# A change to a kernel

A Trainium2 kernel in raw Bass. Each change is traced through the code before it is run; then its result is given, and at the end why.

## The inputs

The reference program's inputs, by name, type and shape:

~~~text
x: float32 [625, 768]
src: int32 [10000]
dst: int32 [10000]
edge_type_34: int32 [10000]
edge_type_8: int32 [10000]
L0_gnn_W1: float32 [8, 768, 768]
L0_gnn_root1: float32 [768, 768]
L0_gnn_b1: float32 [768]
L0_gnn_W2: float32 [8, 768, 768]
L0_gnn_root2: float32 [768, 768]
L0_gnn_b2: float32 [768]
L1_gnn_W_rel: float32 [34, 768, 768]
L1_gnn_W_root: float32 [768, 768]
L1_gnn_b_rgcn: float32 [768]
L1_gnn_W_gcn: float32 [768, 768]
L1_gnn_b_gcn: float32 [768]
L2_gnn_W1: float32 [768, 768]
L2_gnn_a_src1: float32 [8, 96]
L2_gnn_a_dst1: float32 [8, 96]
L2_gnn_b1: float32 [768]
L2_gnn_W2: float32 [768, 768]
L2_gnn_a_src2: float32 [1, 768]
L2_gnn_a_dst2: float32 [1, 768]
L2_gnn_b2: float32 [768]
L3_gnn_W: float32 [64, 64]
L3_gnn_attn_l: float32 [1, 12, 64]
L3_gnn_attn_r: float32 [1, 12, 64]
L3_gnn_W_res: float32 [64, 64]
~~~

## The kernel

This version passes the check below. Parts that the changes do not touch are left out, as marked.

~~~python
from contextlib import ExitStack
import concourse.bass as bass
from concourse import mybir
ALU = mybir.AluOpType
ACT = mybir.ActivationFunctionType
AX = mybir.AxisListType
F32 = mybir.dt.float32
F32R = mybir.dt.float32r
F16 = mybir.dt.float16
I32 = mybir.dt.int32
P = 128
N, D, E = 625, 768, 10000
NG = -(-N // P)
NP = NG * P
LAST = N - (NG - 1) * P
KT = D // P
HALF = D // 2
EP, EC = 125, 80
NT = 84
R0, R1 = 8, 34
# ... lines 21 to 23 left out
TC = 2
TO = NG - TC
NVB = 8
NV = -(-(E // 171) // NVB) * NVB
GB = 6
RB = 8
MB = 4
GU = 2 * GB
CW = NP // 2
EPS = 1e-5
ds = bass.ds
def gnn_kernel(nc, a, out):
    ctx = ExitStack()
    with ctx:
        def sb(name, shape, dt=F32):
            return ctx.enter_context(nc.sbuf_tensor(name, shape, dt))
        def sem(name):
            return ctx.enter_context(nc.semaphore(name))
# ... lines 42 to 45 left out
        w_hi = sb("w_hi", [P, 2, KT, HALF], F32R)
        w_lo = sb("w_lo", [P, 2, KT, HALF], F32R)
        R = sb("R", [P, NG, 780])
# ... lines 49 to 52 left out
        raw = arena[:, 0:4608].rearrange("p (b k n) -> p b k n", b=2, k=KT)
        ust = arena[:, 4608:6528].rearrange("p (g n) -> p g n", g=NG)
        gat = arena[:, 6528:6528 + GB * D].rearrange("p (b n) -> p b n", b=GB)
# ... lines 56 to 66 left out
        onehot = sb("onehot", [P, MB, P])
# ... lines 68 to 80 left out
        oh_r = gat.rearrange("p b n -> p (b n)").bitcast(F16)[:, 0:NT * (R0 + R1)].rearrange("p (t n) -> p t n", t=NT)
        ctw = counts[0:R1, 1].rearrange("p g n -> p (g n)")
        has, rank, key, urow = (ctw[:, NP * i:NP * (i + 1)] for i in range(4))
        ov_f = ctw[0:1, NP * 4:NP * 4 + 4 * TO * R1].rearrange("p (a b) -> p a b", a=4)
        ov_cmp = gat[0:1].rearrange("p b n -> p (b n)").bitcast(F16)[:, 0:NV * TO * R1].rearrange("p (a b) -> p a b", a=NV)
        src_rows = h[:, 0:2 * TC, :]
        hc = [[t[:].rearrange("p k n -> p (k n)")[:, KT * TC * P * i:KT * TC * P * (i + 1)].rearrange("p (k n) -> p k n", k=KT)
# ... lines 88 to 96 stand in the diff
            for d in shape[1:]:
                n *= d
            t = R[:].rearrange("p g n -> p (g n)")[0:shape[0], at[0]:at[0] + n]
            at[0] += n
# ... lines 101 to 139 left out
        keyT = sb("keyT", [P, NG, R1])
        lidx = sb("lidx", [P, TC * R1], I32)
        vidx = sb("vidx", [P, 1], I32)
        urow_g = sb("urow_g", [P, GU])
        ubase = sb("ubase", [P, 2])
        nid = sb("nid", [P, NG], F16)
        ov = sb("ov", [1, 2, NV + 1], I32)
        kinv = sb("kinv", [P, NG, 64])
        ident = sb("ident", [P, P])
        iota = sb("iota", [P, P + 2])
        iota16 = sb("iota16", [P, NP + 1], F16)
# ... lines 151 to 168 left out
        ps = ctx.enter_context(nc.psum_tensor("ps", [P, 8, 512], F32))
# ... lines 170 to 173 left out
        h_d = nc.dram_tensor("h_d", [NP, D], F32, kind="Internal").ap()
        kinv_d = nc.dram_tensor("kinv_d", [NP, R0 + R1], F32, kind="Internal").ap()
        rows_d = nc.dram_tensor("rows_d", [3, 2 * H3, NP], F32, kind="Internal").ap()
        S = {n: sem(n) for n in (
            "x_in edges_in dve_nop w64_in consts vec_ok ln_var ln_std ln_h hT_tp hT_hi hT_lo "
            "w_hi w_lo steps evac pool_idx pool_nop msg_oh agg_pe acc_out "
            "srt_rs srt_ps srt_rhs srt_mm srt_tab cnt_oh cnt_pe k_inv kinv_st w_pr w_done "
            "key_ok key_tp ov_ok urow_st urow_ok u_zero l_oh l_pe l_ix h_st hc_tp hc_hi hc_lo "
            "v_in v_hi v_lo v_mm v_ev "
            "c_oh c_pe ct_tp ct_cp deg_ok deg_sq gcn_y gcn_mm gcn_ev x_ok ln_c ln_cc ct_ln cl_hi "
            "elu_v elu_m elu_e bd_z bd_tp bd_ok ft_mm ft_ev chain out_st").split()}
        w_in = [sem("w_in0"), sem("w_in1")]
# ... lines 186 to 192 stand in the diff
        A = [{m: sem(f"{m}_{n}") for m in ("al_ok row_tp row_cp row_st rs0 rd0 mx mx_ok cl_ok c_ok z_ok l_ok p_ok o_mm o_ev"
                                           + (" rs1 rd1 o_cp o_tp o_r" if n != 1 else "")).split()} for n in range(3)]
        FT_BANK = (0, 4, 6)
        HEADS = ((H2, C2), (1, D), (H3, C3))
# ... lines 197 to 199 left out
        Q_GCN = Q_L1 + 2 * (R1 + 1)
        Q_G1, Q_G2 = Q_GCN + 2, Q_GCN + 4
        Q_END = Q_G2 + 2
        Q_REL = Q_L1 + 2
        S_REL = NG * Q_REL
# ... lines 205 to 216 left out
            return [R1 // 2 * k + r for r in sides_at(R1 // 2, i)]
        ZR = 288
        ZN = 2 * 2 * (R0 - 1)
        assert ZN * ZR >= UMAIN - R0 * NP
# ... lines 221 to 229 stand in the diff
            return psf[:, ds(512 * g, 512)] if c0 == 0 else psf[:, ds(512 * NG + 256 * g, 256)]
        @block.sync
        def _(sp):
            sp.dma_start(x[:, 0:NG - 1, :], a["x"][0:(NG - 1) * P, :].rearrange("(g p) d -> p g d", p=P)).then_inc(S["x_in"], 16)
# ... lines 234 to 240 left out
            def load(it, o, src):
                sp.wait_ge(S["w_lo"], o + 2 * it + 1)
                sp.dma_start(raw[:, o % 2], src).then_inc(w_in[o % 2], 16)
            def halves(w, hf):
                return w[:, hf * HALF:(hf + 1) * HALF].rearrange("(k p) n -> p k n", p=P)
            def rel(w, r, hf):
                return w[ds(r, 1), :, hf * HALF:(hf + 1) * HALF].rearrange("r (k p) n -> p (r k) n", p=P)
            def store(it, o, r, hf):
                for g in range(NG):
                    sp.wait_ge(S["evac"], 5 * (o + 2 * it) + g + 3)
                    sp.dma_start(U[ds(r * NP + g * P, P), hf * HALF:(hf + 1) * HALF], ust[:, g, :]).then_inc(u_st[g], 16)
            def phase(Wr, root, o, nr, after):
                def pair(it):
                    for j in range(2):
                        load(it, o + 2 + j, rel(Wr, it + 1, j))
                        store(it, o + j, it, j)
                        f = 2 * it + j + (0 if o == Q_C1 else ZN // 2)
                        sp.dma_start(U[ds(f * ZR + R0 * NP, ZR), :].rearrange("r (c n) -> (r c) n", n=256).rearrange("(t p) n -> p t n", p=96),
                                     z16[0:96].bitcast(F32).unsqueeze(1).to_broadcast([96, ZR * D // 256 // 96, 256])
                                     ).then_inc(S["u_zero"], 16)
# ... lines 261 to 280 left out
            def vector(name, v):
# ... lines 282 to 288 left out
                sp.dma_start(vec[:, v % 2, :], src.partition_broadcast(P)).then_inc(v_in[v % 2], 16)
# ... lines 290 to 299 left out
            sp.dma_start(h_d.rearrange("(g p) d -> p g d", p=P), h[:]).then_inc(S["h_st"], 16)
            Wr = a["L1_gnn_W_rel"]
            sp.wait_ge(S["u_zero"], 16 * ZN)
            def store_rel(it, j):
                for g in range(TC):
                    sp.wait_ge(S["evac"], S_REL + 2 * TC * it + TC * j + g + 3)
                    sp.dma_start(U[ds(it * (TC * P) + UMAIN + g * P, P), j * HALF:(j + 1) * HALF],
# ... lines 307 to 325 stand in the diff
            vector("L1_gnn_b_gcn", 3)
            for k in range(2):
                load(0, Q_G1 + k, halves(a["L2_gnn_W1"], k))
            def spread(row, j, buf, done):
                sp.dma_start(buf[:, j, :], row.rearrange("o n -> (o n)").partition_broadcast(P)).then_inc(done, 16)
            def attention(n, v, bias):
# ... lines 332 to 341 left out
                def pair(it):
                    for j in range(2):
                        sp.wait_ge(s["row_cp"], 2 * (2 * it + j) + 2)
                        spread(rows_d[n, ds(2 * it + j + 2, 1), :], j, rowS, s[f"rs{j}"])
                    for j in range(2):
                        sp.wait_ge(s["z_ok"], 5 * (2 * it + j) + 5)
                        spread(rows_d[n, ds(2 * it + j + 2 + H, 1), :], j, rowD, s[f"rd{j}"])
# ... lines 349 to 368 left out
        def _(pool):
            pool.memset(x[:, NG - 1, :], 0.0).then_inc(S["consts"], 1)
            pool.memset(ident[:], 0.0).then_inc(S["consts"], 1)
# ... lines 372 to 376 left out
            pool.iota(nid[:], [[P, NG]], base=0, channel_multiplier=1, allow_small_or_imprecise_dtypes=True).then_inc(S["consts"], 1)
# ... lines 378 to 386 left out
            pool.iota(iota16[:], [[1, NP + 1]], base=0, channel_multiplier=0, allow_small_or_imprecise_dtypes=True).then_inc(S["consts"], 1)
            pool.iota(iota128[:], [[P, EC]], base=0, channel_multiplier=0, allow_small_or_imprecise_dtypes=True).then_inc(S["consts"], 1)
            def indices(table, it, j, k):
                pool.tensor_copy(ixb[:, j:j + GB], ix[:, table, ds(GU * it + j, GB)]).then_inc(S["pool_idx"], 1)
                pool.wait_ge(S["pool_idx"], NT // GB * k + 2 * it + j // GB + 1)
                pool.sem_inc(S["pool_nop"], 1)
            def gathers(phase):
                table = (0, 0, 3)[phase]
                for t in range(NT):
                    pool.wait_ge(S["agg_pe"], NT * phase + t + 1)
                    b = (NT * phase + t) % RB
                    pool.indirect_dma_start(out=ring[:, b, :], out_offset=None, in_=U[0:NP * (R0, R0, R1)[phase], :],
                                            in_offset=bass.IndirectOffsetOnAxis(ap=ix[:, table, t:t + 1], axis=0)).then_inc(g_in[b], 16)
            pool.wait_ge(S["srt_tab"], 1)
            pool.wait_ge(S["kinv_st"], 16)
            with pool.Fori(0, NT // GU) as it:
                for j in range(GU):
# ... lines 404 to 406 left out
                    pool.indirect_dma_start(out=kgat[:, j, :], out_offset=None, in_=kinv_d,
                                            in_offset=bass.IndirectOffsetOnAxis(ap=ixb[:, j:j + 1], axis=0)).then_inc(k_in[j // GB], 16)
# ... lines 409 to 412 left out
            pool.wait_ge(S["ov_ok"], 1)
# ... lines 414 to 416 left out
            pool.wait_ge(S["l_ix"], 1)
            pool.wait_ge(S["h_st"], 16)
            pool.wait_ge(S["hT_tp"], 3 * KT)
# ... lines 420 to 423 left out
            for b in range(R1 // 2):
                for j in range(2):
                    pool.wait_ge(S["hc_tp"], 6 * b + 3 * j + 3)
                    for g in range(TC):
# ... lines 428 to 433 stand in the diff
                    if b >= 2:
                        pool.wait_ge(S["urow_ok"], b - 1)
                    for k in range(GB):
                        pool.indirect_dma_start(out=urow_g[:, GB * (b % 2) + k:GB * (b % 2) + k + 1], out_offset=None, in_=urow_d,
                                                in_offset=bass.IndirectOffsetOnAxis(ap=ix[:, 1, GB * b + k:GB * b + k + 1], axis=0)).then_inc(k_in[b % 2], 16)
# ... lines 439 to 450 stand in the diff
                pool.wait_ge(v_st[j], n_ov * 16 + 16)
                pool.sem_inc(S["pool_nop"], 1)
            gathers(2)
        @block.scalar
        def _(act):
            cp, rl = ACT.Copy, ACT.Relu
            def split(it, o):
                act.wait_ge(w_in[o % 2], 16 * (it + o // 2 + 1))
                act.wait_ge(S["steps"], 5 * (o + 2 * it) + 5)
                act.activation(w_hi[:, o % 2], raw[:, o % 2], cp).then_inc(S["w_hi"], 1)
            def evac(it, o, g, dst, stored):
                s = 5 * (o + 2 * it) + g
                act.wait_ge(S["steps"], s + 11)
                if stored is not None:
                    act.wait_ge(u_st[g], stored)
                act.activation(dst, ps[:, (o + g) % 2, 0:HALF] if len(dst.shape) == 2 else
                               ps[:, (o + g) % 2, 0:HALF].rearrange("p (h c) -> p h c", h=dst.shape[1]), cp).then_inc(S["evac"], 1)
# ... lines 468 to 470 left out
            def transpose(k, fn):
                for kt in range(KT):
                    act.wait_ge(S["hT_tp"], KT * k + kt + 1)
                    b = 2 * (kt % 2)
                    act.activation(hT_hi[:, kt, :], psf[:, 512 * b:512 * b + NP], fn).then_inc(S["hT_hi"], 1)
            def phase(o, nr, st):
                def pair(it, first=False):
                    for j in range(2):
                        split(it, o + j + 1)
                        for g in range(NG):
                            evac(it, o + j, g, ust[:, g, :], None if first and j == 0 else 16 * (st + 2 * it + j))
                lo = 0
                if st == 0:
                    pair(0, True)
                    lo = 1
                with act.Fori(lo, nr) as it:
                    pair(it)
                for j in range(2):
                    split(0, o + 2 * nr + j + 1)
                    for g in range(NG):
                        evac(0, o + 2 * nr + j, g, R[:, g, j * HALF:(j + 1) * HALF], None)
# ... lines 492 to 497 stand in the diff
                    for g in range(NG):
                        evac(0, o + j, g, R[:, g, j * HALF:(j + 1) * HALF], None)
                for i in range(3):
                    hc_part(0, 0, i)
                def pair(it, last):
                    for rr in range(2):
                        for j in range(2):
                            end = last and rr == 1
                            if not (end and j == 1):
# ... lines 507 to 512 stand in the diff
                                act.wait_ge(u_st[TC * j + g], 16 * (2 * it + rr + st))
                                act.activation(ust[:, TC * j + g, :], ps[:, g, 0:HALF], cp).then_inc(S["evac"], 1)
                                if TC * j + g < 3 and not end:
                                    hc_part(it + rr, 1 - rr, TC * j + g)
                with act.Fori(0, R1 // 2 - 1) as it:
                    pair(it, False)
                pair(R1 // 2 - 1, True)
                act.wait_ge(S["evac"], S_REL + 2 * TC * R1 + 2)
                for j in range(2):
                    for g in range(TC):
                        act.dma_start(U[(R1 - 1) * TC * P + UMAIN + g * P:(R1 - 1) * TC * P + UMAIN + (g + 1) * P, j * HALF:(j + 1) * HALF],
# ... lines 524 to 551 stand in the diff
            act.sem_inc(S["evac"], 2)
            for j in range(2):
                act.sem_inc(v_st[j], 16)
            ln(0)
            split(0, 0)
            transpose(0, rl)
            phase(Q_C1, R0, ST_C1)
            transpose(1, rl)
# ... lines 560 to 564 left out
            for s in range(NG):
                act.wait_ge(S["ct_tp"], s + 1)
                b = 4 + 2 * (s % 2)
                act.activation(CT[:, s, :], psf[:, 512 * b:512 * b + NP], cp).then_inc(S["ct_cp"], 1)
# ... lines 569 to 583 left out
            def logs(n):
                if n == 0:
                    act.wait_ge(S["ct_ln"], 1)
                for t in range(NG):
                    act.activation(cl_hi[:, t, :], CT[:, t, :], cp).then_inc(S["cl_hi"], 1)
            def rows(n):
                H, s = HEADS[n][0], A[n]
                act.wait_ge(s["row_tp"], 1)
                act.activation(alT[0:2 * H, :], psf[0:2 * H, 1024:1024 + NP], cp).then_inc(s["row_cp"], 1)
            def head_rows(n, it, j, part):
# ... lines 594 to 597 left out
                act.activation(mrow[0:2, j, c], ps[0:2, 7, 0:c.stop - c.start], cp).then_inc(s["row_cp"], 1)
            def tiles_(n, out_tile):
                H, s = HEADS[n][0], A[n]
                def z(it, i):
# ... lines 602 to 605 left out
                    act.activation(zt[:, t, :], rowD[:, j % 2, :], rl,
                                   bias=AL[n][:, t, 3, ds(2 * it + j, 1)], scale=0.8).then_inc(s["z_ok"], 1)
                def e(it, i):
# ... lines 609 to 611 left out
                    act.activation(out_tile(i % 2, i % NG), zt[:, i % NG, :], ACT.Exp,
                                   bias=AL[n][:, i % NG, 2, ds(2 * it + i // NG, 1)]).then_inc(s["p_ok"], 1)
                def sums_copy(hd):
# ... lines 615 to 617 left out
                    act.activation(oT[0:c + 1, :].rearrange("p (b n) -> p b n", b=2), ps[0:c + 1, 2:4, 0:NP // 2], cp).then_inc(s["o_cp"], 1)
# ... lines 619 to 662 left out
            for i in range(2 * NG):
# ... lines 664 to 666 left out
                if i < NG:
                    act.activation(R[:, g, :].rearrange("p (h c) -> p h c", c=C3 + 1)[:, :, 0:C3],
                                   src.rearrange("p (h c) -> p h c", c=C3), cp).then_inc(S["ft_ev"], 1)
                else:
                    act.activation(h[:, g, :], src, cp).then_inc(S["ft_ev"], 1)
# ... lines 672 to 678 left out
        def _(dve):
# ... lines 680 to 701 left out
            def transpose(k, relu):
                for kt in range(KT):
                    dve.wait_ge(S["hT_hi"], KT * k + kt + 1)
                    b = 2 * (kt % 2)
                    src, hi = psf[:, 512 * b:512 * b + NP], hT_hi[:, kt, :].bitcast(F32)
                    if relu:
                        dve.scalar_tensor_tensor(hT_lo[:, kt, :], src, 0.0, hi, ALU.max, ALU.subtract).then_inc(S["hT_lo"], 1)
                    else:
                        dve.tensor_tensor(hT_lo[:, kt, :], src, hi, ALU.subtract).then_inc(S["hT_lo"], 1)
            def split(it, o):
                dve.wait_ge(S["w_hi"], o + 2 * it + 1)
                dve.tensor_tensor(w_lo[:, o % 2], raw[:, o % 2], w_hi[:, o % 2].bitcast(F32), ALU.subtract).then_inc(S["w_lo"], 1)
# ... lines 714 to 798 left out
            def c_side(part):
                def side(it, stride, o):
# ... lines 801 to 806 left out
                    dve.tensor_scalar(oh_s[:, o % 2, 0:n], iota16[:, 1 + CW * part:1 + CW * part + n], tab[:, 0, ds(t, 1)],
                                      None, ALU.is_equal).then_inc(S["c_oh"], 1)
                return side
            def messages(ph):
                with dve.Fori(0, NT // GU) as it:
                    for o in range(GU):
# ... lines 813 to 815 left out
                        dve.tensor_scalar(onehot[:, b, :], iota[:, 1:P + 1], tab[:, 1, ds(t, 1)], wgt[:, ph // 2, ds(t, 1)],
                                          ALU.is_equal, ALU.mult).then_inc(S["msg_oh"], 1)
            def sources():
# ... lines 819 to 825 left out
                dve.sem_inc(S["key_ok"], 1)
                counts_out(0)
            def keys():
                dve.wait_ge(S["key_tp"], 1)
                dve.tensor_copy(keyT[:].rearrange("p t r -> p (t r)"), ps[:, 3, 0:NG * R1])
                for k in range(TO):
                    ins = dve.tensor_scalar(ov_f[:, 0, R1 * k:R1 * (k + 1)], ps[0:1, 3, NG * R1:(NG + 1) * R1], float((TC + k) * P), None, ALU.is_gt)
                link(ins)
            def further_list():
                link(dve.tensor_tensor_scan(ov_f[:, 1, :], ov_f[:, 0, :], ov_f[:, 0, :], 0.0, ALU.add, ALU.max))
                link(dve.tensor_tensor(ov_cmp, ov_f[:, 1, :].unsqueeze(1).to_broadcast([1, NV, TO * R1]),
                                       iota[0:1, 0:NV].unsqueeze(2).to_broadcast([1, NV, TO * R1]), ALU.is_le))
                place, rel = ov_f[:, 2, 0:NV], ov_f[:, 3, 0:NV]
                link(dve.tensor_reduce(rel, ov_cmp, AX.X, ALU.add))
# ... lines 840 to 846 stand in the diff
                dve.wait_ge(S["l_pe"], r + 1)
                for g in range(NG):
                    ins = dve.tensor_scalar(oh_l[:, b, g, :], iota16[:, 1:TC * P + 1], keyT[:, g, ds(r, 1)], None, ALU.is_equal)
                ins.then_inc(S["l_oh"], 1)
            def hc_part(it, j, i):
                dve.wait_ge(S["hc_hi"], 6 * it + 3 * j + i + 1)
                dve.scalar_tensor_tensor(hc[j][1][:, 2 * i:2 * i + 2, :], ps[:, 7, :].rearrange("p (k n) -> p k n", k=2), 0.0,
                                         hc[j][0][:, 2 * i:2 * i + 2, :].bitcast(F32), ALU.max, ALU.subtract).then_inc(S["hc_lo"], 1)
            def bias(o, v, j):
                if j == 0:
                    dve.wait_ge(v_in[v % 2], 16 * (v // 2 + 1))
# ... lines 858 to 865 stand in the diff
                    hc_part(0, 0, i)
                bias(o, v, 1).then_inc(S["vec_ok"], 1)
                dve.wait_ge(S["vec_ok"], v + 1)
                for t in range(LEAD):
                    side(0, stride, t)
                def pair(it, sides, last=False):
                    for rr in range(2):
                        for j in range(2):
                            end = last and rr == 1
# ... lines 875 to 880 stand in the diff
                                if sides:
                                    for t in sides_at(stride, TC * (2 * rr + j) + g, 4 * TC):
                                        if not (isinstance(it, int) and stride * it + t + LEAD >= NT):
                                            side(it, stride, t + LEAD)
                lo = (NT - LEAD) // stride
# ... lines 886 to 913 stand in the diff
                def ahead(it, t):
                    if not (isinstance(it, int) and stride * it + t + LEAD >= NT):
                        side(it, stride, t + LEAD)
                def pair(it, sides):
                    for j in range(2):
                        split(it, o + j + 1)
                        if sides:
                            for i in range(5 * j, 5 * j + 5):
                                for t in sides_at(stride, i):
                                    ahead(it, t)
                lo = 0
                if side:
# ... lines 926 to 943 left out
                    dve.wait_ge(S["l_pe"], R1 + 2)
                    dve.tensor_copy(lidx[:], ps[:, 7, 0:TC * R1]).then_inc(S["l_ix"], 1)
# ... lines 946 to 972 left out
            def counts_out(part):
                dve.wait_ge(S["c_pe"], NT * (part + 1) + 2)
                dve.tensor_copy(C[:, :, CW * part:CW * (part + 1)], ps[:, 2:2 + NG, 0:CW]).then_inc(S["acc_out"], 1)
            def sums_out(ph, into_x):
# ... lines 977 to 982 left out
                ins.then_inc(S["acc_out"], 1)
            dve.wait_ge(S["consts"], 14)
            dve.sem_inc(S["w_lo"], 2)
            dve.sem_inc(S["w_done"], 2)
            dve.sem_inc(S["hc_lo"], 1)
            dve.sem_inc(S["v_lo"], 2)
# ... lines 989 to 1001 left out
            dve.sem_inc(S["bd_ok"], 1)
# ... lines 1003 to 1009 left out
            dve.wait_ge(S["acc_out"], 3)
# ... lines 1011 to 1016 left out
            dve.wait_ge(S["acc_out"], 5)
            link(dve.tensor_reduce(deg[:], C, AX.X, ALU.add))
            link(dve.tensor_scalar(deg[:], deg[:], 1.0, None, ALU.add))
            dve.sem_inc(S["deg_ok"], 1)
# ... lines 1021 to 1028 left out
            dve.wait_ge(v_in[1], 32)
            dve.tensor_tensor(x[:], x[:], vec[:, 1, :].unsqueeze(1).to_broadcast([P, NG, D]), ALU.add).then_inc(S["vec_ok"], 1)
            dve.wait_ge(S["vec_ok"], 4)
            dve.wait_ge(S["evac"], 5 * (Q_GCN + 2) + 2)
# ... lines 1033 to 1128 left out
            def all_heads(n, put, steps, beside=None):
                H = HEADS[n][0]
                def pair(it, first, last):
                    for i in range(2 * NG):
                        logits(n, it, i)
                        if i % NG < 3 and not last:
                            maximum(n, it + 1, i // NG, ((0, 1), (2, 3), (4,))[i % NG])
                        if i == 3 and not first:
                            head_out(n, it - 1, 1, put, steps)
                        if i == NG + 3:
                            head_out(n, it, 0, put, steps)
# ... lines 1140 to 1219 left out
        def _(pe):
            def transpose(k, half_done=None):
                for kt in range(KT):
                    b = 2 * (kt % 2)
                    if half_done is not None and kt % (KT // 2) == 0:
                        pe.wait_ge(half_done, kt // (KT // 2) + 1)
                    if kt >= 2:
                        pe.wait_ge(S["hT_lo"], KT * k + kt - 1)
                    for g in range(NG):
                        ins = pe.transpose(psf[:, 512 * b + P * g:512 * b + P * (g + 1)], h[:, g, P * kt:P * (kt + 1)], ident[:])
                    ins.then_inc(S["hT_tp"], 1)
            def step(it, o, g):
                s = 5 * (o + 2 * it) + g
                if g == 0:
                    pe.wait_ge(S["w_lo"], o + 2 * it + 3)
                pe.wait_ge(S["evac"], s + 1)
                acc = ps[:, (o + g) % 2, 0:HALF]
                product(acc, (hT_hi, hT_lo), o % 2, slice(P * g, P * (g + 1))).then_inc(S["steps"], 1)
# ... lines 1238 to 1244 left out
            def clear(i, banks):
                if i:
                    pe.wait_ge(S["acc_out"], i)
# ... lines 1248 to 1251 left out
            def c_side(part):
                def side(it, stride, o):
# ... lines 1254 to 1260 left out
                    pe.matmul(bank(g, CW), oh_d[:, b, :], oh_s[:, b, 0:CW], start=False, stop=True, skip_group_check=True).then_inc(S["c_pe"], 1)
                return side
            def messages(ph, q, i):
                pe.wait_ge(S["evac"], 5 * q + 2)
# ... lines 1265 to 1289 left out
            def phase(o, nr, stride=0, side=None):
                def pair(it, sides):
                    for j in range(2):
                        for g in range(NG):
                            step(it, o + j, g)
                            if sides:
                                for t in sides_at(stride, 5 * j + g):
                                    if not (isinstance(it, int) and stride * it + t >= NT):
                                        side(it, stride, t)
# ... lines 1299 to 1313 left out
                if o == Q_C1:
                    pair(0, False)
                    def steps(k0, k1):
                        for k in range(k0, k1):
                            step(0, o + 2 + k // NG, k % NG)
# ... lines 1319 to 1337 left out
            def keys():
                pe.wait_ge(S["key_ok"], 1)
                pe.wait_ge(S["acc_out"], 2)
                for g in range(NG):
                    pe.transpose(ps[:, 3, R1 * g:R1 * (g + 1)], key[:, P * g:P * (g + 1)], ident[0:R1, 0:R1])
                pe.transpose(ps[0:1, 3, R1 * NG:R1 * (NG + 1)], rank[:, NP - 1:NP], ident[0:R1, 0:R1]).then_inc(S["key_tp"], 1)
                pe.matmul(ps[:, 7, :], z16[:, 0:P], z16[:], start=True, stop=True)
            def node_list(r, b):
                pe.wait_ge(S["l_oh"], r + 1)
                for k in range(TC):
                    for g in range(NG):
                        ins = pe.matmul(ps[:, 7, TC * r + k:TC * r + k + 1], oh_l[:, b, g, P * k:P * (k + 1)], nid[:, g:g + 1],
                                        start=False, stop=True, skip_group_check=True)
                ins.then_inc(S["l_pe"], 1)
            def product(acc, part, j, kt_rows):
                n = 0
                for kt in range(KT):
                    hi, lo = (t[:, kt, kt_rows] for t in part)
                    for l, r in ((hi, w_hi), (hi, w_lo), (lo, w_hi)):
# ... lines 1357 to 1362 stand in the diff
                        pe.wait_ge(hc_in[j], 16 * TC * it + 16 * TC)
                    pe.wait_ge(S["hc_lo"], 6 * it + 3 * j + i + 1)
                    for k in range(2):
                        kt = 2 * i + k
                        for g in range(TC):
                            ins = pe.transpose(ps[:, 7, P * (TC * k + g):P * (TC * k + g + 1)],
                                               src_rows[:, TC * j + g, P * kt:P * (kt + 1)], ident[:])
                    ins.then_inc(S["hc_tp"], 1)
                for j in range(2):
# ... lines 1372 to 1379 stand in the diff
                            for g in range(TC):
                                k = TC * (2 * rr + j) + g
                                if g == 0:
                                    pe.wait_ge(S["w_lo"], Q_REL + 4 * it + 2 * rr + j + 3)
                                if j + g == 0:
                                    pe.wait_ge(S["hc_lo"], 6 * it + 3 * rr + 4)
                                pe.wait_ge(S["evac"], S_REL + 4 * TC * it + k + 1)
# ... lines 1387 to 1392 stand in the diff
                lo = NT // stride
                with pe.Fori(0, lo) as it:
                    pair(it, True)
                with pe.Fori(lo, R1 // 2 - 1) as it:
                    pair(it, False)
                pair(R1 // 2 - 1, False, True)
# ... lines 1399 to 1425 stand in the diff
            pe.wait_ge(S["consts"], 14)
            pe.wait_ge(S["ln_h"], NG)
            transpose(0)
            pe.wait_ge(S["w64_in"], 64)
            for k in range(2):
                ins = pe.transpose(ps[:, 4, 64 * k:64 * k + 64], w64[:, k, :], ident[0:64, 0:64])
# ... lines 1432 to 1435 left out
            pe.wait_ge(S["hT_lo"], KT)
            phase(Q_C1, R0)
            messages(0, Q_C2, 0)
            pe.wait_ge(S["acc_out"], 1)
            transpose(1)
            pe.wait_ge(S["hT_lo"], 2 * KT)
            clear(1, range(2, 8))
            phase(Q_C2, R0, 18, c_side(0))
            pe.wait_ge(S["l_ix"], 1)
# ... lines 1445 to 1447 left out
            pe.wait_ge(S["hT_lo"], 3 * KT)
# ... lines 1449 to 1452 left out
            pe.wait_ge(S["acc_out"], 5)
# ... lines 1454 to 1461 left out
            pe.wait_ge(S["hT_lo"], 4 * KT)
# ... lines 1463 to 1467 left out
            for i in range(2 * NG):
# ... lines 1469 to 1474 left out
                pe.matmul(acc, ident[:], R[:, j, cols], start=False, stop=True).then_inc(S["gcn_mm"], 1)
            pe.wait_ge(S["ln_h"], 3 * NG)
            transpose(4)
            pe.wait_ge(S["hT_lo"], 5 * KT)
# ... lines 1479 to 1511 left out
            def tiles_(n):
                H, c = HEADS[n]
                s = A[n]
                for m, v in (("o_mm", 2), ("o_tp", 1), ("o_ev", 2)):
                    pe.sem_inc(s[m], v)
# ... lines 1517 to 1542 left out
            for n in range(3):
                pe.sem_inc(A[n]["p_ok"], 10)
# ... lines 1545 to 1550 left out
            pe.wait_ge(S["hT_lo"], 6 * KT)
# ... lines 1552 to 1607 left out
~~~

## The check

Each version is built for the chip and then run in the instruction-level simulator with its race detector on. The run must end, and the outputs must be finite and agree with the reference within bounds. A version can fail by a data race, a semaphore race, a deadlock, NaN or inf, wrong values, a read of memory that it has not written, or a refusal by the build. The simulator fills memory that was never written with NaN and refuses most reads of bytes that still belong to an earlier tile. The race detector takes semaphore waits and drains, with what follows from them, as order. Queue order serves between TensorE's matmuls and transposes, except in the row-tile case below; on another engine it does not order a compute instruction's write after an earlier compute instruction's read, whatever the distance. It also counts as data races, when nothing orders them, two engines on one PSUM bank and 32-partition quadrant, reads included; two matmuls from different row tiles of one tiling mode into one bank and quadrant; and two Pool instructions in which different Q7 cores both read or both write the same 16 partitions, the cores being counted from each operand's start partition. A wait on an engine's compute instruction covers its earlier compute instructions. Most reads of SBUF or PSUM bytes last written under another tensor's name are refused, padding included.

## Change 1, to the kernel above

~~~diff
--- before.py
+++ after.py
@@ -88,9 +88,9 @@
                for t in (hT_hi, hT_lo)] for i in range(2)]
         hv_hi, hv_lo = (t[:].rearrange("p k n -> p (k n)")[:, 0:KT * P].rearrange("p (k n) -> p k n", k=KT)
                         for t in (hT_hi, hT_lo))
-        ohl = gat.rearrange("p b n -> p (b n)").bitcast(F16)
+        oh_v = onehot[:].rearrange("p b n -> p (b n)").bitcast(F16)[:, 0:NG * P].rearrange("p (t n) -> p t n", t=NG)
+        raw_v = [gat.rearrange("p b n -> p (b n)").rearrange("p (b k n) -> p b k n", b=2, k=KT), raw]
         oh_l = h[:].rearrange("p g d -> p (g d)").bitcast(F16)[:, 0:2 * NG * TC * P].rearrange("p (b t n) -> p b t n", b=2, t=NG)
-        oh_v = ohl[:, 0:NG * P].rearrange("p (t n) -> p t n", t=NG)
         at = [0]
         def edge(shape, dt=F32):
             n = 1
@@ -186,7 +186,7 @@
         v_in = [sem("v_in0"), sem("v_in1")]
         u_st = [sem(f"u_st{g}") for g in range(NG)]
         hc_in = [sem("hc_in0"), sem("hc_in1")]
-        vw_in = [sem("vw_in0"), sem("vw_in1")]
+        vw_in = [[sem(f"vw_in{k}{j}") for j in range(2)] for k in range(2)]
         v_st = [sem(f"v_st{j}") for j in range(2)]
         k_in = [sem("k_in0"), sem("k_in1")]
         g_in = [sem(f"g_in{b}") for b in range(RB)]
@@ -221,9 +221,11 @@
         def each_further(eng, n_ov, steps):
             with eng.Fori(0, NV // NVB) as b:
                 with eng.If(b * NVB < n_ov):
-                    with eng.Fori(0, NVB) as i:
-                        with eng.If(b * NVB + i < n_ov):
-                            steps(b * NVB + i)
+                    with eng.Fori(0, NVB // 2) as i:
+                        for k in range(2):
+                            c = b * NVB + i * 2 + k
+                            with eng.If(c < n_ov):
+                                steps(c, k, b * (NVB // 2) + i)
         def sums(c0, g=None):
             if g is None:
                 return ps[:, 0:NG, :] if c0 == 0 else psf[:, 512 * NG:512 * NG + 256 * NG].rearrange("p (g n) -> p g n", g=NG)
@@ -307,19 +309,25 @@
                                  ust[:, TC * j + g, :]).then_inc(u_st[TC * j + g], 16)
             for j in range(2):
                 load(0, Q_REL + j, rel(Wr, 0, j))
+            sp.wait_ge(S["ov_ok"], 1)
+            n_ov = sp.value_load(ov[0:1, 0, NV:NV + 1], min_val=0, max_val=NV)
+            r_first = sp.value_load(ov[0:1, 0, 0:1], min_val=0, max_val=R1 - 1)
+            for j in range(2):
+                sp.dma_start(raw_v[0][:, j], rel(Wr, r_first, j)).then_inc(vw_in[0][j], 16)
             with sp.Fori(0, R1 - 1) as it:
                 for j in range(2):
                     load(it, Q_REL + 2 + j, rel(Wr, it + 1, j))
                     store_rel(it, j)
+            def further_w(c, k, q):
+                with sp.If(c + 1 < n_ov):
+                    r = sp.value_load(ov[0:1, 0, ds(c + 1, 1)], min_val=0, max_val=R1 - 1)
+                    for j in range(2):
+                        if k == 0:
+                            sp.wait_ge(S["w_lo"], Q_REL + 2 * R1 + 1 + j)
+                        sp.wait_ge(S["v_lo"], 2 * c + j + 1)
+                        sp.dma_start(raw_v[1 - k][:, j], rel(Wr, r, j)).then_inc(vw_in[1 - k][j], 16)
+            each_further(sp, n_ov, further_w)
             sp.wait_ge(S["w_lo"], Q_REL + 2 * R1 + 2)
-            sp.wait_ge(S["ov_ok"], 1)
-            n_ov = sp.value_load(ov[0:1, 0, NV:NV + 1], min_val=0, max_val=NV)
-            def further_w(c):
-                r = sp.value_load(ov[0:1, 0, ds(c, 1)], min_val=0, max_val=R1 - 1)
-                for j in range(2):
-                    sp.wait_ge(S["v_lo"], 2 * c + j + 1)
-                    sp.dma_start(raw[:, j], rel(Wr, r, j)).then_inc(vw_in[j], 16)
-            each_further(sp, n_ov, further_w)
             sp.wait_ge(S["v_lo"], n_ov * 2 + 2)
             for k in range(2):
                 load(0, Q_GCN + k, halves(a["L1_gnn_W_gcn"], k))
@@ -428,6 +436,10 @@
                         pool.indirect_dma_start(out=src_rows[:, TC * j + g, :], out_offset=None, in_=h_d,
                                                 in_offset=bass.IndirectOffsetOnAxis(ap=lidx[:, 2 * TC * b + TC * j + g:2 * TC * b + TC * j + g + 1],
                                                                                     axis=0)).then_inc(hc_in[j], 16)
+                if b == 0:
+                    pool.wait_ge(S["l_ix"], 2)
+                    pool.indirect_dma_start(out=h[:, 2 * TC, :], out_offset=None, in_=h_d,
+                                            in_offset=bass.IndirectOffsetOnAxis(ap=vidx[:], axis=0)).then_inc(S["v_in"], 16)
                 if 0 < b <= NT // GB:
                     urow_out(b - 1)
                 if b < NT // GB:
@@ -439,12 +451,14 @@
             pool.wait_ge(S["urow_ok"], NT // GB)
             pool.wait_ge(S["ov_ok"], 1)
             n_ov = pool.value_load(ov[0:1, 0, NV:NV + 1], min_val=0, max_val=NV)
-            def further_rows(c):
-                pool.wait_ge(S["l_ix"], c + 2)
-                pool.sem_inc(S["pool_nop"], 1)
-                pool.indirect_dma_start(out=h[:, 0, :], out_offset=None, in_=h_d,
-                                        in_offset=bass.IndirectOffsetOnAxis(ap=vidx[:], axis=0)).then_inc(S["v_in"], 16)
+            def further_rows(c, k, q):
+                with pool.If(c + 1 < n_ov):
+                    pool.wait_ge(S["l_ix"], c + 3)
+                    pool.sem_inc(S["pool_nop"], 1)
+                    pool.indirect_dma_start(out=h[:, 2 * TC, :], out_offset=None, in_=h_d,
+                                            in_offset=bass.IndirectOffsetOnAxis(ap=vidx[:], axis=0)).then_inc(S["v_in"], 16)
             each_further(pool, n_ov, further_rows)
+            pool.wait_ge(S["v_lo"], 4)
             for g in range(2 * TC):
                 pool.wait_ge(u_st[g], 16 * (ST_L1 + R1))
             for j in range(2):
@@ -492,6 +506,14 @@
             def hc_part(it, j, i):
                 act.wait_ge(S["hc_tp"], 6 * it + 3 * j + i + 7)
                 act.activation(hc[j][0][:, 2 * i:2 * i + 2, :], ps[:, 7, :].rearrange("p (k n) -> p k n", k=2), rl).then_inc(S["hc_hi"], 1)
+            def further_hi(k, q, j):
+                act.wait_ge(vw_in[k][j], 16 * q + 16)
+                act.activation(w_hi[:, j], raw_v[k][:, j], cp).then_inc(S["v_hi"], 1)
+            def further_part(c):
+                for i in range(2):
+                    act.wait_ge(S["hc_tp"], 3 * R1 + 6 + 2 * c + i + 1)
+                    act.activation(hv_hi[:, 3 * i:3 * i + 3, :], ps[:, 2 + i, 0:HALF].rearrange("p (k n) -> p k n", n=P),
+                                   rl).then_inc(S["hc_hi"], 1)
             def relations(o, st):
                 for j in range(2):
                     split(0, o + j + 1)
@@ -507,6 +529,10 @@
                                 act.wait_ge(w_in[1 - j], 16 * (2 * it + rr + j + Q_REL // 2 + 1))
                                 act.wait_ge(S["steps"], S_REL + 4 * TC * it + TC * (2 * rr + j) + 10)
                                 act.activation(w_hi[:, 1 - j], raw[:, 1 - j], cp).then_inc(S["w_hi"], 1)
+                            else:
+                                further_part(0)
+                                act.wait_ge(S["steps"], S_REL + 4 * TC * it + TC * (2 * rr + j) + 10)
+                                further_hi(0, 0, 0)
                             for g in range(TC):
                                 k = TC * (2 * rr + j) + g
                                 act.wait_ge(S["steps"], S_REL + 4 * TC * it + k + 11)
@@ -524,28 +550,27 @@
                                       ust[:, TC * j + g, :]).then_inc(u_st[TC * j + g], 16)
                 act.sem_inc(S["evac"], S_SKIP)
             def further():
+                further_hi(0, 0, 1)
                 for g in range(2 * TC):
                     act.wait_ge(u_st[g], 16 * (ST_L1 + R1))
                 act.wait_ge(S["ov_ok"], 1)
                 n_ov = act.value_load(ov[0:1, 0, NV:NV + 1], min_val=0, max_val=NV)
-                def tile(c):
-                    for j in range(2):
-                        act.wait_ge(vw_in[j], 16 * c + 16)
-                        act.activation(w_hi[:, j], raw[:, j], cp).then_inc(S["v_hi"], 1)
-                        if j == 0:
-                            for i in range(2):
-                                act.wait_ge(S["hc_tp"], 3 * R1 + 6 + 2 * c + i + 1)
-                                act.activation(hv_hi[:, 3 * i:3 * i + 3, :], ps[:, 2 + i, 0:HALF].rearrange("p (k n) -> p k n", n=P),
-                                               rl).then_inc(S["hc_hi"], 1)
+                def tile(c, m, q):
                     r = act.value_load(ov[0:1, 0, ds(c, 1)], min_val=0, max_val=R1 - 1)
                     k = act.value_load(ov[0:1, 1, ds(c, 1)], min_val=0, max_val=TO - 1)
                     for j in range(2):
                         act.wait_ge(S["v_mm"], 2 * c + j + 1)
                         act.wait_ge(v_st[j], 16 * c + 16)
-                        act.activation(ust[:, j, :], ps[:, j, 0:HALF], cp).then_inc(S["v_ev"], 1)
+                        act.activation(ust[:, j, :], ps[:, 4 + j, 0:HALF], cp).then_inc(S["v_ev"], 1)
+                        if j == 0:
+                            with act.If(c + 1 < n_ov):
+                                further_hi(1 - m, q + m, 0)
                     for j in range(2):
-                        act.wait_ge(S["v_ev"], 2 * c + j + 1)
+                        act.wait_ge(S["v_ev"], 2 * c + j + 3)
                         act.dma_start(U[ds(r * (TO * P) + k * P, P), j * HALF:(j + 1) * HALF], ust[:, j, :]).then_inc(v_st[j], 16)
+                    with act.If(c + 1 < n_ov):
+                        further_part(c + 1)
+                        further_hi(1 - m, q + m, 1)
                 each_further(act, n_ov, tile)
                 split(0, Q_GCN)
             act.wait_ge(S["consts"], 14)
@@ -840,7 +865,7 @@
                 link(dve.tensor_scalar(place, rel, float(R1), None, ALU.is_ge))
                 link(dve.scalar_tensor_tensor(place, rel, 2.0 * R1, place, ALU.is_ge, ALU.add))
                 link(dve.scalar_tensor_tensor(rel, place, -float(R1), rel, ALU.mult, ALU.add))
-                dve.tensor_copy(ov[:, 0, 0:NV], rel)
+                dve.tensor_scalar(ov[:, 0, 0:NV], rel, float(R1 - 1), None, ALU.min)
                 dve.tensor_copy(ov[:, 1, 0:NV], place)
                 dve.tensor_copy(ov[:, 0, NV:NV + 1], ov_f[:, 1, TO * R1 - 1:TO * R1]).then_inc(S["ov_ok"], 1)
             def list_one_hot(r, b):
@@ -858,8 +883,27 @@
                 dve.wait_ge(S["evac"], 5 * (o + j + 1) + 2)
                 rh = R[:, :, j * HALF:(j + 1) * HALF]
                 return dve.tensor_tensor(rh, rh, vec[:, v % 2, j * HALF:(j + 1) * HALF].unsqueeze(1).to_broadcast([P, NG, HALF]), ALU.add)
+            def further_one_hot(c):
+                r = dve.value_load(ov[0:1, 0, ds(c, 1)], min_val=0, max_val=R1 - 1)
+                k = dve.value_load(ov[0:1, 1, ds(c, 1)], min_val=0, max_val=TO - 1)
+                for g in range(NG):
+                    ins = dve.tensor_scalar(oh_v[:, g, :], iota16[:, ds(k * P + TC * P + 1, P)], keyT[:, g, ds(r, 1)], None, ALU.is_equal)
+                ins.then_inc(S["l_oh"], 1)
+            def further_index(c):
+                dve.wait_ge(S["l_pe"], R1 + c + 3)
+                dve.tensor_copy(vidx[:], ps[:, 6, 0:1]).then_inc(S["l_ix"], 1)
+            def further_lo(c, k, j):
+                dve.wait_ge(S["v_hi"], 2 * c + j + 1)
+                dve.tensor_tensor(w_lo[:, j], raw_v[k][:, j], w_hi[:, j].bitcast(F32), ALU.subtract).then_inc(S["v_lo"], 1)
+            def further_part(c):
+                for i in range(2):
+                    dve.wait_ge(S["hc_hi"], 3 * R1 + 2 * c + i + 1)
+                    dve.scalar_tensor_tensor(hv_lo[:, 3 * i:3 * i + 3, :], ps[:, 2 + i, 0:HALF].rearrange("p (k n) -> p k n", n=P), 0.0,
+                                             hv_hi[:, 3 * i:3 * i + 3, :].bitcast(F32), ALU.max, ALU.subtract).then_inc(S["hc_lo"], 1)
             def relations(o, v, stride, side):
                 split(0, o + 1)
+                further_one_hot(0)
+                further_index(0)
                 bias(o, v, 0)
                 split(0, o + 2)
                 for i in range(3):
@@ -875,6 +919,9 @@
                             if not (end and j == 1):
                                 dve.wait_ge(S["w_hi"], Q_REL + 4 * it + 2 * rr + j + 2)
                                 dve.tensor_tensor(w_lo[:, 1 - j], raw[:, 1 - j], w_hi[:, 1 - j].bitcast(F32), ALU.subtract).then_inc(S["w_lo"], 1)
+                            else:
+                                further_part(0)
+                                further_lo(0, 0, 0)
                             for g in range(TC):
                                 if TC * j + g < 3 and not end:
                                     hc_part(it + rr, 1 - rr, TC * j + g)
@@ -886,28 +933,21 @@
                 with dve.Fori(0, lo) as it:
                     pair(it, True)
                 pair(lo, True)
-                with dve.Fori(lo + 1, R1 // 2 - 1) as it:
+                pair(lo + 1, False)
+                counts_out(1)
+                for it in range(lo + 2, R1 // 2 - 1):
                     pair(it, False)
                 pair(R1 // 2 - 1, False, True)
-                counts_out(1)
+                further_lo(0, 0, 1)
             def further():
                 n_ov = dve.value_load(ov[0:1, 0, NV:NV + 1], min_val=0, max_val=NV)
-                def tile(c):
-                    r = dve.value_load(ov[0:1, 0, ds(c, 1)], min_val=0, max_val=R1 - 1)
-                    k = dve.value_load(ov[0:1, 1, ds(c, 1)], min_val=0, max_val=TO - 1)
-                    for g in range(NG):
-                        ins = dve.tensor_scalar(oh_v[:, g, :], iota16[:, ds(k * P + TC * P + 1, P)], keyT[:, g, ds(r, 1)], None, ALU.is_equal)
-                    ins.then_inc(S["l_oh"], 1)
-                    dve.wait_ge(S["l_pe"], R1 + c + 3)
-                    dve.tensor_copy(vidx[:], ps[:, 6, 0:1]).then_inc(S["l_ix"], 1)
-                    for j in range(2):
-                        dve.wait_ge(S["v_hi"], 2 * c + j + 1)
-                        dve.tensor_tensor(w_lo[:, j], raw[:, j], w_hi[:, j].bitcast(F32), ALU.subtract).then_inc(S["v_lo"], 1)
-                        if j == 0:
-                            for i in range(2):
-                                dve.wait_ge(S["hc_hi"], 3 * R1 + 2 * c + i + 1)
-                                dve.scalar_tensor_tensor(hv_lo[:, 3 * i:3 * i + 3, :], ps[:, 2 + i, 0:HALF].rearrange("p (k n) -> p k n", n=P), 0.0,
-                                                         hv_hi[:, 3 * i:3 * i + 3, :].bitcast(F32), ALU.max, ALU.subtract).then_inc(S["hc_lo"], 1)
+                def tile(c, m, q):
+                    further_one_hot(c + 1)
+                    further_index(c + 1)
+                    with dve.If(c + 1 < n_ov):
+                        further_lo(c + 1, 1 - m, 0)
+                        further_part(c + 1)
+                        further_lo(c + 1, 1 - m, 1)
                 each_further(dve, n_ov, tile)
                 split(0, Q_GCN)
             def phase(o, nr, v, stride=0, side=None):
@@ -1357,6 +1397,18 @@
                         ins = pe.matmul(acc, l, r[:, j, kt, :], start=(n == 0), stop=(n == 3 * KT - 1))
                         n += 1
                 return ins
+            def further_index(c):
+                pe.wait_ge(S["l_oh"], R1 + c + 1)
+                for g in range(NG):
+                    ins = pe.matmul(ps[:, 6, 0:1], oh_v[:, g, :], nid[:, g:g + 1], start=(g == 0), stop=(g == NG - 1))
+                ins.then_inc(S["l_pe"], 1)
+            def further_turned(c):
+                pe.wait_ge(S["v_in"], 16 * c + 16)
+                pe.wait_ge(S["hc_lo"], 3 * R1 + 2 * c + 1)
+                for kt in range(KT):
+                    ins = pe.transpose(ps[:, 2 + kt // 3, P * (kt % 3):P * (kt % 3 + 1)], h[:, 2 * TC, P * kt:P * (kt + 1)], ident[:])
+                    if kt % 3 == 2:
+                        ins.then_inc(S["hc_tp"], 1)
             def relations(stride, side):
                 def hc_part(it, j, i):
                     if i == 0:
@@ -1372,8 +1424,10 @@
                     for g in range(NG):
                         step(0, Q_L1 + j, g)
                 pe.wait_ge(S["l_ix"], 1)
+                further_index(0)
                 for i in range(3):
                     hc_part(0, 0, i)
+                pe.wait_ge(S["l_ix"], 2)
                 def pair(it, sides, last=False):
                     for rr in range(2):
                         for j in range(2):
@@ -1387,6 +1441,9 @@
                                 product(ps[:, g, 0:HALF], hc[rr], j, slice(P * g, P * (g + 1))).then_inc(S["steps"], 1)
                                 if TC * j + g < 3 and not (last and rr == 1):
                                     hc_part(it + rr, 1 - rr, TC * j + g)
+                                if last and rr == 1 and TC * j + g == TC - 1:
+                                    pe.wait_ge(S["acc_out"], 4)
+                                    further_turned(0)
                                 if sides:
                                     for t in sides_at(stride, k, 4 * TC):
                                         side(it, stride, t)
@@ -1399,27 +1456,20 @@
                 pe.wait_ge(S["evac"], S_REL + 2 * TC * R1 + 2)
                 pe.sem_inc(S["steps"], S_SKIP)
             def further():
-                pe.wait_ge(S["evac"], 5 * Q_GCN + 2)
                 n_ov = pe.value_load(ov[0:1, 0, NV:NV + 1], min_val=0, max_val=NV)
-                def tile(c):
-                    pe.wait_ge(S["l_oh"], R1 + c + 1)
-                    for g in range(NG):
-                        ins = pe.matmul(ps[:, 6, 0:1], oh_v[:, g, :], nid[:, g:g + 1], start=(g == 0), stop=(g == NG - 1))
-                    ins.then_inc(S["l_pe"], 1)
-                    pe.wait_ge(S["v_in"], 16 * c + 16)
-                    pe.wait_ge(S["hc_lo"], 3 * R1 + 2 * c + 1)
-                    for kt in range(KT):
-                        ins = pe.transpose(ps[:, 2 + kt // 3, P * (kt % 3):P * (kt % 3 + 1)], h[:, 0, P * kt:P * (kt + 1)], ident[:])
-                        if kt % 3 == 2:
-                            ins.then_inc(S["hc_tp"], 1)
+                def tile(c, m, q):
+                    further_index(c + 1)
                     pe.wait_ge(S["hc_lo"], 3 * R1 + 2 * c + 3)
                     for j in range(2):
                         pe.wait_ge(S["v_lo"], 2 * c + j + 3)
-                        product(ps[:, j, 0:HALF], (hv_hi, hv_lo), j, slice(0, P)).then_inc(S["v_mm"], 1)
+                        product(ps[:, 4 + j, 0:HALF], (hv_hi, hv_lo), j, slice(0, P)).then_inc(S["v_mm"], 1)
+                    with pe.If(c + 1 < n_ov):
+                        further_turned(c + 1)
                 each_further(pe, n_ov, tile)
-                pe.wait_ge(S["v_ev"], n_ov * 2)
+                pe.wait_ge(S["v_ev"], n_ov * 2 + 2)
             pe.sem_inc(S["l_pe"], 2)
             pe.sem_inc(S["hc_tp"], 6)
+            pe.sem_inc(S["v_ev"], 2)
             pe.sem_inc(S["steps"], 10)
             pe.sem_inc(S["c_pe"], 2)
             pe.sem_inc(S["agg_pe"], RB)
~~~

### Trace

1. The hunks in order.
 - Views: `oh_v` moves from `gat` to `onehot`; `raw_v` is `[gat, raw]`.
 - Semaphores: `vw_in` becomes 2x2.
 - `each_further` passes `c`, parity `k` and `q = c//2`.
 - SP loads tile 0's weights into `gat` early, then tile c+1 into the other buffer.
 - Pool gathers tile 0 into `h[:, 4]` at `b == 0`, later tile c+1.
 - ACT gets `further_hi` and `further_part`; products are read from banks 4, 5 and `v_ev` is shifted by 2.
 - DVE clamps `rel` to 33, adds helpers, starts tile 0 inside `relations`, and moves `counts_out(1)` earlier.
 - PE issues `further_index(0)` (bank 6) and `further_turned(0)` (banks 2, 3) inside `relations`, with products in banks 4, 5.

2. Views. `onehot` holds 4*128 fp32, which is 1024 fp16; `oh_v` needs 640. `gat` has 6*768 = 4608 fp32, and `raw_v[0]` needs 2*6*384 = 4608. Both fit. `oh_v` is written whole by `further_one_hot` before PE reads it. In `further_one_hot`, the largest iota slice with k = 2 ends at 256+256+1+128 = 641 = NP+1, in range. The clamp covers an empty entry: 102 gives place 2 and rel 34, clamped to 33.

3. Does SP's early load into `gat` meet `ov_cmp`? SP waits `ov_ok`, incremented by a DVE instruction after every `ov_cmp` read. Closed. The ring's placement is left out; Pool's new `v_lo >= 4` and the `v_st` wait hold `gathers(2)` back.

4. Weight buffers. Tile 0 uses `gat`, tile 1 `raw`, tile 2 `gat`. For c = 0, k = 0, SP waits `w_lo` at `Q_REL + 2*R1 + 1 + j`, the last relation's split of half j, then loads `raw`. For c = 1 it waits `v_lo >= 3 + j`, which is tile 0's split (2 preset plus 1 + j), then refills `gat`. ACT's wait for tile c+1 uses `q + m`: c = 0 gives q = 0 on buffer 1; c = 1 gives q = 1 on buffer 0, the second load there, count 32. The counts agree.

5. Index counters. `l_pe` is preset 2, plus 34 lists, so `R1+3 = 37` is `further_index(0)`. `l_oh >= 35` is the first further one-hot. `l_ix` is 1 for `lidx`, 2 for tile 0. Pool for tile 1 waits `l_ix >= 3`. Is `vidx` overwritten during gather 0? PE's `further_index(1)` follows `further_turned(0)`, which waited `v_in >= 16`; DVE writes `vidx` only after that `l_pe`. Closed. The same chain protects `h[:, 4]`, since its transposes precede that matmul on PE. The first gather follows `h_st` and `hT_tp >= 18`.

6. Can the hoisted work deadlock? DVE's `further_index(0)` follows split `o+1`, so `w_lo` already covers both root halves that the ten PE steps need. PE then issues `further_index(0)`. SP's loads of `Q_REL + j` need only those same splits. Pool's `b == 0` waits on `l_ix >= 2` after `hc_tp` 3 and 6, which the preset 6 meets. In the last pair PE turns tile 0 after k = 5; it needs `acc_out >= 4`, and DVE gives it before its last pair. No cycle shows.

7. Last pair operands. `hv_hi` lies inside `hc[0]`; rr = 1 reads `hc[1]`, and `further_turned(0)` follows all rr = 0 products on the TensorE queue. `further_hi(0, 0, 0)` waits for the step of k = 5, the last reader of weight slot 0. `hc_tp` is 6 + 102 and then two more; `hc_lo` is 1 + 102 and then two more. All match.

8. Products of tile c+1 in banks 4, 5: PE waits `hc_lo`, which follows ACT's `further_part(c+1)`, itself after both evacuations of tile c. With a further tile c, banks 2, 3 are rewritten only after PE's `hc_lo >= 3*R1 + 2*c + 3`. Closed.

9. Is bank 6 free at `further_index(0)`? `counts_out(1)` reads `ps[:, 2:2 + NG, 0:CW]`, banks 2 to 6, columns 0 to 319. Its sums come from PE's `pe.matmul(bank(g, CW), ..., start=False, ...)`, run as sides of the pairs in `relations`. The lines that define `bank` and call `clear` there are left out, but g = 4 must land in `ps[:, 6, 0:320]`, because `counts_out` reads it there.

10. `relations` on PE is printed whole and holds no clear of the count banks, so they must be ready when it is entered. Inside it, before pair 0, `further_index(0)` runs `pe.matmul(ps[:, 6, 0:1], oh_v[:, g, :], nid[:, g:g + 1], start=(g == 0), ...)`. The PSUM page of the Trainium skill states that a first matmul clears the bits of the whole bank on the written quadrants, and that a later one without the flag adds where the bit is set and overwrites where it is clear.

11. Run it: after the five matmuls, column 0 of bank 6 holds tile 0's node ids and its bits are set. Columns 1 to 319 have clear bits; the first count matmul overwrites them, correctly. On column 0 it adds. `pe.wait_ge(S["l_ix"], 2)` only orders DVE's read of the ids before the sums; it does not remove the ids. So `C[p, 4, 320]` becomes the count plus a node id, for every slot p that tile 0 fills. `deg` and the attention counts take this: a count of 0 or 1 turns into hundreds.

12. When are the ids nonzero? When some relation has more than 256 listed nodes, so `n_ov >= 1`. With about 294 edges per relation over 625 nodes, uniform input would give about 234 distinct nodes with a spread near 12, so one or so of 34 lists passing 256 is likely. Preparing tile 0 unconditionally also fits inputs that have such a list.

13. With `n_ov = 0` the ids are all 0 and column 0 stays right. Then, however, ACT's `split(0, Q_GCN)` writes `w_hi[:, 0]`, while DVE's `further_lo(0, 0, 0)` reads it. SP's GCN load waits for `v_lo` only up to 2, the preset, so no printed wait orders that read before the write: a race. With `n_ov >= 1`, ACT's wait on `v_mm` covers it.

14. Ranking: with at least one further tile, every schedule adds node ids into one count column, and step 8's waits show no race beside it. The race of step 13 needs an input with no further tile, which is less likely. The forecast is finite but wrong outputs from bank 6, column 0.

Verdict before the run: it gives wrong values (chance of passing: 7 in 100).

### Result

The version failed with a data race.

~~~text
PsumBankConflict: PSUM bank conflict (core 0): PE WRITE(ps) and the earlier DVE READ(ps) both use PSUM bank 6, partitions 0-31, and nothing orders them: the earlier instruction is DVE instruction #1232 and engine PE is only synchronized with DVE instructions through #1231.
Prior Instruction I-6618 : DVE TensorCopy wait:S[l_pe]>=R[DVE_tmp_6615] out=[dt.int32@vidx_set:[[1, 128], [1, 1]]] in=[dt.float32@ps_set+3072:[[4096, 128], [1, 1]]]  update:S[l_ix]++1
Current Instruction I-18256 :  PE Matmult out=[dt.float32@ps_set+3072:[[4096, 128], [1, 512]]] in=[dt.float16@z16_set:[[512, 128], [1, 512]], dt.float16@z16_set:[[512, 128], [1, 128]]] start_tensor_calc=True stop_tensor_calc=True tile_size=(128, 128) tile_position=(0, 0) 
~~~

## Trying a fix

The earlier DVE read is `dve.tensor_copy(vidx[:], ps[:, 6, 0:1])`, #1232; its register-held wait on `l_pe` marks the loop's `further_index(c + 1)`. PE's z16 matmul zeroes all 512 columns, likely a left-out `clear` after `further()`. PE is synchronized through #1231 only. At c = n_ov - 1 the change still makes index n_ov unconditionally, but `further_turned` stands under `If`, so no `v_in` wait follows that copy; `v_ev` does not cover it. `l_ix` then ends at n_ov + 2, and PE must wait for that count before leaving bank 6. The same bank is also shared wrongly earlier: as step 11 counts, index 0 leaves ids below the part 1 counts. Bank 7 can hold them, provided `l_ix` 2 is awaited before `hc_part` overwrites it.

~~~diff
--- before.py
+++ after.py
@@ -890,7 +890,7 @@
                     ins = dve.tensor_scalar(oh_v[:, g, :], iota16[:, ds(k * P + TC * P + 1, P)], keyT[:, g, ds(r, 1)], None, ALU.is_equal)
                 ins.then_inc(S["l_oh"], 1)
-            def further_index(c):
+            def further_index(c, b=6):
                 dve.wait_ge(S["l_pe"], R1 + c + 3)
-                dve.tensor_copy(vidx[:], ps[:, 6, 0:1]).then_inc(S["l_ix"], 1)
+                dve.tensor_copy(vidx[:], ps[:, b, 0:1]).then_inc(S["l_ix"], 1)
             def further_lo(c, k, j):
                 dve.wait_ge(S["v_hi"], 2 * c + j + 1)
@@ -904,5 +904,5 @@
                 split(0, o + 1)
                 further_one_hot(0)
-                further_index(0)
+                further_index(0, 7)
                 bias(o, v, 0)
                 split(0, o + 2)
@@ -1398,8 +1398,8 @@
                         n += 1
                 return ins
-            def further_index(c):
+            def further_index(c, b=6):
                 pe.wait_ge(S["l_oh"], R1 + c + 1)
                 for g in range(NG):
-                    ins = pe.matmul(ps[:, 6, 0:1], oh_v[:, g, :], nid[:, g:g + 1], start=(g == 0), stop=(g == NG - 1))
+                    ins = pe.matmul(ps[:, b, 0:1], oh_v[:, g, :], nid[:, g:g + 1], start=(g == 0), stop=(g == NG - 1))
                 ins.then_inc(S["l_pe"], 1)
             def further_turned(c):
@@ -1425,8 +1425,8 @@
                         step(0, Q_L1 + j, g)
                 pe.wait_ge(S["l_ix"], 1)
-                further_index(0)
+                further_index(0, 7)
+                pe.wait_ge(S["l_ix"], 2)
                 for i in range(3):
                     hc_part(0, 0, i)
-                pe.wait_ge(S["l_ix"], 2)
                 def pair(it, sides, last=False):
                     for rr in range(2):
@@ -1468,4 +1468,5 @@
                 each_further(pe, n_ov, tile)
                 pe.wait_ge(S["v_ev"], n_ov * 2 + 2)
+                pe.wait_ge(S["l_ix"], n_ov + 2)
             pe.sem_inc(S["l_pe"], 2)
             pe.sem_inc(S["hc_tp"], 6)
~~~

`l_ix` is 2 after tile 0's index and grows by one in each of n_ov passes, so the new wait is reachable and covers the last copy. Bank 7 is free at index 0, because the wait on `l_oh` covers DVE's earlier reads; DVE's copy needs none of the delayed `hc_part` work, so no cycle arises. Remaining risks are left-out users of bank 7, another hidden race, and step 13's case without further tiles, which this patch leaves alone. Chance of passing: 80 in 100.

The patched version passed the check.

The pass confirms that the `l_ix` wait orders the last copy. The `l_ix` wait was not run without the move of index 0 to bank 7, so the wrong sums are unproven, and the patched version was not run on a chip. The patch cures the fault but gives up an overlap: the first `hc_part` calls now wait for DVE's copy. The `clear` was a guess at left-out lines. SP's load for `Q_GCN` still lacks a wait that covers `further_lo(0, 0, 0)` when n_ov = 0.

## Why change 1 failed

The deciding rule is the check's: a TensorE write and a VectorE read of one PSUM bank and quadrant need an order. In the passing kernel, PE waited for every copy from bank 6 into `vidx` through Pool's gather and `v_in`.

On a chip the PSUM page calls an overlap a `PSUM_COLLISION` error, so the hazard is real, though that needs a late copy; not run.

The trace in hindsight. No step ran `further_index(c + 1)` for c = n_ov - 1. Step 5 rightly closed `vidx` through "`further_turned(0)`, which waited `v_in >= 16`", but it did not ask about bank 6 after the last copy. Step 14's "step 8's waits show no race beside it" rested on banks 2 to 5 alone. Listing who waits for the last `l_ix` increment would have shown that nobody on PE does.

Steps 9 to 11 found a second fault, likely real by the PSUM page. The patched version takes tile 0's ids out of bank 6, but no run shows the wrong values: the race stopped the first one. Step 13's race for n_ov = 0 is not removed by the patched version. It is not run either: the register-held wait in the message puts the copy in the loop, so a further tile existed.

To carry over. When a loop is changed to prepare its next trip early, run the last trip: each PSUM read in it must be ordered, directly or through other waits, before another engine next writes that bank and quadrant, since the usual consumer's wait may be skipped there.
